# A change to a kernel

A Trainium2 kernel in raw Bass for eight cores. Each change is traced through the code before it is run; then its result is given, and at the end why.

## The inputs

From the reference program:

~~~python
kernel_name = 'mk_adj_preln_d4_adj_r2_ec4d1a'
~~~

The reference program's inputs, by name, type and shape, before any split over the cores:

~~~text
x: float32 [8, 1024, 128]
adj: int32 [8, 1024, 1024]
nodemask: float32 [8, 1024]
L0_gnn_weight: float32 [3, 128, 128]
L0_gnn_w_ih: float32 [384, 128]
L0_gnn_w_hh: float32 [384, 128]
L0_gnn_b_ih: float32 [384]
L0_gnn_b_hh: float32 [384]
L1_gnn_Wq: float32 [128, 128]
L1_gnn_Wk: float32 [128, 128]
L1_gnn_Wv: float32 [128, 128]
L1_gnn_Wo: float32 [128, 128]
L1_gnn_bo: float32 [128]
L2_gnn_W: float32 [128, 128]
L2_gnn_a: float32 [256, 1]
L3_gnn_W: float32 [128, 128]
L3_gnn_a: float32 [256, 1]
~~~

## The kernel

This version passes the check below. Parts that the changes do not touch are left out, as marked.

~~~python
from contextlib import ExitStack
from itertools import zip_longest
import concourse.bass as bass
from concourse import mybir
F32, BF16, F16, I32 = mybir.dt.float32, mybir.dt.bfloat16, mybir.dt.float16, mybir.dt.int32
ACT = mybir.ActivationFunctionType
ALU = mybir.AluOpType
P = 128
G, N, D = 8, 1024, 128
T = N // P
HALF = N // 2
TH = T // 2
LAYERS = 3
HEADS, HD = 8, 16
PAIRS = HEADS // 2
SLOT = 32
PARTS = 3
Q_BLOCKS = (0, 0, 1)
K_BLOCKS = (1, 0, 0)
ROWS = HD * len(Q_BLOCKS)
TOPS = 2
GROUP = P // 2
REST = HD * 2 * (PAIRS - 1)
TOP_UNIT = 64.0
LOW_TOP = -float(2 ** 21)
UNITS = 2 * PAIRS
ROW_BANKS, SCORE_BANKS = 3, 4
LAG = T // 2
UNIT_STEPS = T * PAIRS + LAG
AHEAD = 6
SLOPE = 0.2
EPS = 1e-5
NO_EDGE = -float(2 ** 100)
LOWEST = -3.0e38
LOW_F2 = -float(2 ** 70)
YBUFS, GBUFS = 8, 4
STEPS = 2 * T
RELUS_AHEAD = 4
TOP_AT = 5
ROW_STEPS = (9, 11, 13, 15)
BANK_STEPS = tuple(u for u in range(STEPS) if u not in ROW_STEPS)
FIRSTS = (TH, TH + 1)
NORM_FIRST = 3
WARM_START, WARM_FOLD, WARM_QKV, WARM_TOPS, WARM_AHEAD, WARM_SCORES, WARM_NORM, WARM_HALF = 21, 13, 7, 8, 2, 3, 20, 5
WARM_MAXIMA, WARM_ROWS = ((2, 2), (4, 4)), 4
WEXT = D + 3
PER_BANK = 3
STAGES = T
H_SCALE = float(2 ** 12)
PROBS = 16
OW = 132
GRU_COLS = {"ident": P, "wih_t": 3 * D, "w0_t": LAYERS * D, "whh_t": 3 * D, "bih": 3, "bhh": 3}
LATE_COLS = {"gat_wt": 2 * D, "gat_a": 4, "gat_arep": 4 * P, "wq": P + REST, "wk": P + REST, "wv": D, "wo": D,
             "wo_last": 2 * D, "bo": D, "slot_sum": P, "row_parts": 3}
def columns_of(tile, widths):
    at = 0
    for width in widths.values():
        yield tile[:, at:at + width]
        at += width
def build(nc, x, adj, adj_t, nodemask, gru_pack, late_pack, gat_w, out):
    with ExitStack() as ctx:
        def sb(name, shape, dt=F32):
            return ctx.enter_context(nc.sbuf_tensor(name, shape, dt))
        def sem(name):
            return ctx.enter_context(nc.semaphore(name))
# ... lines 66 to 104 left out
        edge01 = sb("edge01", [P, T, N], F16)
        noedge = sb("noedge", [P, T, N], BF16)
        noedge_t = sb("noedge_t", [P, T, N], BF16)
        crossed = sb("crossed", [P, T, HALF], BF16)
        stage = sb("stage", [P, STAGES, N], I32)
# ... lines 110 to 118 left out
        work = sb("work", [P, PROBS, HALF])
        q_rows = sb("q_rows", [P, PAIRS, N], F16)
        k_rows = sb("k_rows", [P, PAIRS, N], F16)
        qp = sb("qp", [P, 2, N], F16)
        kp = sb("kp", [P, 2, N], F16)
        vp = sb("vp", [P, T, HEADS, SLOT])
        rowmax = sb("rowmax", [P, 2, PAIRS, 2 * T])
        maxrest = sb("maxrest", [P, 2, 2 * TH])
        maxpart = sb("maxpart", [P, 2, 2 * TOPS * TH], F16)
        maxrow = sb("maxrow", [2 * TOPS * TH, 2, P], F16)
        pvs = stage[:, 2:4, :].rearrange("p a (b n) -> p (a b) n", b=2).bitcast(F32)
        rl = stage[:, 4, 0:HALF].bitcast(F32)
        first_hi = stage[:, 5, :].bitcast(F16).rearrange("p (i n) -> p i n", i=4)
        rcp = sb("rcp", [P, 4 * TH])
        ctxn = stage[:, 0:2, :].rearrange("p a (b n) -> p (a b) n", b=2).bitcast(F32)
        junk = h_parts[:, :, :].bitcast(BF16)
        wh = sb("wh", [P, T, OW])
        fcol = sb("fcol", [P, T, 3])
        mf2h = sb("mf2h", [P, 2, T]); mf2 = sb("mf2", [P, T]); gx = sb("gx", [P, T]); gm = sb("gm", [P, T])
        rinv = sb("rinv", [P, T])
        psum = ctx.enter_context(nc.psum_tensor("banks", [P, 8, HALF], F32))
        halves = (slice(0, HALF), slice(HALF, N))
        quarters = (slice(0, HALF // 2), slice(HALF // 2, HALF))
        def two_banks(k):
            return psum[:, k:k + 2, :].rearrange("p a b -> p (a b)")
        workn = work[:, :, :].rearrange("p (a b) n -> p a (b n)", b=2)
# ... lines 145 to 159 left out
        WH_BANKS = len(wh_banks[0])
        f1_bank, f2_bank = (4, 7), (5, 6)
        last_sums, spread = 7, (4, 5, 6, 7)
        def score_bank(u):
            n = BANK_STEPS.index(u)
            return (4, 7)[n % 2] if u < T else (4, 7, 6)[n % 3]
        def last_in_bank(u):
            return max((m for m in BANK_STEPS if m < u and score_bank(m) == score_bank(u)), default=None)
        def less_top_bank(k, half):
            return (wh_banks[k][2], f2_bank[0])[half]
        def sums(k, half):
            b = (bank_b, bank_a)[half][k][0]
            return psum[:, b:b + 2, 0:2 * OW].rearrange("p b (t c) -> p b t c", c=OW)
        gru_in, late_in = sem("gru_in"), sem("late_in")
        consts_ready, filled_s, folded, wfold_psum, wfold_ready = (
            sem(n) for n in ("consts_ready", "filled", "folded", "wfold_psum", "wfold_ready"))
        CONSTS, FILLS = 6, 14
        edge_ready, noedge_t_ready = sem("edge_ready"), sem("noedge_t_ready")
        x_in, stored = sem("x_in"), sem("stored")
        names = ("chain var_ready rstd_ready norm_ready turned hT_ready "
                 "hs_ready hnat_ready hi_ready lo_ready agg_ready aggT_ready hn_ready r_ready "
                 "n_ready z_ready rT_ready zT_ready wT_ready t_ready nT_ready h_ready back_ready "
                 "rowsq_ready sumsq_psum sumsq_saved bounded grow_ready product_ready shrink_ready weights_grown units_in "
                 "first_ready first_hi_ready rows0_ready proj_ready part1_ready rest_ready part2_ready rows_in maxpart_ready maxrow_ready rowmax_done "
                 "later_low later_rows hsum_ready crossed_in lone_psum lone_ready vsum_psum vsum_saved vsum_cut vsum_in "
                 "slot_ready slot_free v_psum v_ready score_ready prob_ready pv_done pair_saved "
                 "wh_psum wh_ready f2_ready f1_psum f1_ready fcol_saved alone_ready alone_psum alone_saved "
                 "small less_one top_ready top_psum toprow_ready lesstop_psum wsum_ready rowrelu_ready gscore_ready relu_ready arg_ready gprob_ready "
                 "gpv_step gout_ready elu_out result_ready mask_in divided ctx_in rcp_ready spread_ready last_divided wo_ready gfold_ready").split()
        S = {n: sem(n) for n in names}
        stage_in = [sem(f"stage_in{k}") for k in range(STAGES)]
        stage_used = [sem(f"stage_used{k}") for k in range(STAGES)]
        max_in = [sem(f"max_in{u}") for u in range(UNITS)]
        def row_uses(unit):
            hp, half = divmod(unit, 2)
            return [("row", unit, hp, half * TH + i, a, h) for i in range(TH) for a in range(2) for h in range(2)]
        lead_uses = row_uses(0) + [("max", 0)] + row_uses(1)[:AHEAD]
        step_uses = row_uses(1)[AHEAD:]
        for unit in range(2, UNITS):
# ... lines 199 to 201 left out
        step_uses += [("max", UNITS - 1)] + [("sum", hp) for hp in range(PAIRS - 1)]
        slot_order = lead_uses + step_uses + [("sum", PAIRS - 1), ("wo",)]
        slot_at = {u: n for n, u in enumerate(slot_order)}
        def slot_bank(n):
            return n % ROW_BANKS
        def score_at(n):
            return ROW_BANKS + n % SCORE_BANKS
        def streams(step):
            at = [(half, *divmod(step - half * LAG, T)) for half in range(2)]
            return [(half, hp, kt) for half, hp, kt in at if step >= half * LAG and hp < PAIRS]
        jobs = [(step, half, hp, kt, a) for step in range(UNIT_STEPS) for a in (0, 1) for half, hp, kt in streams(step)]
        first_job = [sum(1 for j in jobs if j[0] < step) for step in range(UNIT_STEPS + 1)]
        def unit_ends(step):
            return [2 * hp + half for half, hp, kt in streams(step) if kt == T - 1]
        FIRST_ROWS = ((0, 0, 0), (1, 0, 2), (1, 1, 1))
        LATER_ROWS = 4
        rest_bank = ((3, 7), (5, 6))
        block = ctx.enter_context(nc.Block())
        gru_loads = [(gru_s[:], gru_pack)]
        late_loads = [(late_s[:], late_pack), (gw_s[:, :, 0:D], gat_w)]
        ROW_LOADS = 2 * (len(Q_BLOCKS) + len(K_BLOCKS))
        def rows_of(eng, keys, part):
            blocks, src, dst = ((Q_BLOCKS, qp, q_rows), (K_BLOCKS, kp, k_rows))[keys]
            eng.wait_ge(S[("part1_ready", "part2_ready")[part]], 2 * (keys + 1))
            for n, p in enumerate(blocks):
                if p == part:
                    for a in range(2):
                        eng.dma_start(dst[a * GROUP + n * HD:a * GROUP + (n + 1) * HD, 1:PAIRS, :],
                                      src[a * REST // 2:(a + 1) * REST // 2, part, :]).then_inc(S["rows_in"], 16)
        @block.sync
        def _(sp):
# ... lines 233 to 235 left out
            for n in range(2 * T):
# ... lines 237 to 240 left out
                if n >= STAGES:
                    sp.wait_ge(stage_used[k], 1)
                sp.dma_start(stage[:, k, :], (adj, adj_t)[n // T][t * P:(t + 1) * P, :]).then_inc(stage_in[k], 16)
            sp.dma_start(mask_s[:, :], nodemask).then_inc(S["mask_in"], 16)
            sp.wait_ge(noedge_t_ready, T)
            for r in range(2):
                sp.dma_start(crossed[(1 - r) * GROUP:(2 - r) * GROUP, :, :], noedge_t[r * GROUP:(r + 1) * GROUP, :, HALF:N]
# ... lines 248 to 252 left out
            def contexts(hp):
                sp.wait_ge(S["divided"], hp + 1)
                for j in range(4):
                    row = (2 * hp + j % 2) * HD
                    sp.dma_start(ctx_all[row:row + HD, halves[j // 2]], ctxn[SLOT * j:SLOT * j + HD, hp, :]).then_inc(S["ctx_in"], 16)
            def maxima_in(unit):
                hp, half = divmod(unit, 2)
                sp.wait_ge(S["maxrow_ready"], unit + 1)
                for a in range(2):
                    row = a * GROUP + ROWS
                    sp.dma_start(q_rows[row:row + TOPS, hp, halves[half]],
                                 maxrow[a * TOPS * TH:(a + 1) * TOPS * TH, unit % 2, :]).then_inc(max_in[unit], 16)
            for p in range(2):
                for keys in range(2):
# ... lines 267 to 280 left out
        def _(pool):
            norms = [0]
            def deviations(*hs):
                for h in hs:
                    c = slice(h * TH, (h + 1) * TH)
                    norms[0] += 1
                    pool.wait_ge(S["var_ready"], norms[0])
                    pool.tensor_tensor(rstd[:, c], var[:, c], minus_half[:, c], ALU.pow).then_inc(S["rstd_ready"], 1)
# ... lines 289 to 300 left out
            pool.memset(top_units[:], -1.0).then_inc(filled_s, 1)
            pool.memset(vparts[:], 0.0).then_inc(filled_s, 1)
            pool.wait_ge(filled_s, 11)
            pool.memset(top_units[0:1, :], -TOP_UNIT).then_inc(filled_s, 1)
            pool.memset(vparts[:, 0, :, HD:HD + 1], float(N)).then_inc(filled_s, 1)
            pool.memset(hsum[:], 0.0).then_inc(filled_s, 1)
            pool.wait_ge(filled_s, FILLS)
            for n in range(T, 2 * T):
                k, t = n % STAGES, n % T
                pool.wait_ge(stage_in[k], 16 * (n // STAGES + 1))
                pool.tensor_scalar(noedge_t[:, t, :], stage[:, k, :], 0.0, NO_EDGE, ALU.is_le, ALU.mult
                                   ).then_inc(noedge_t_ready, 1)
            pool.wait_ge(S["sumsq_saved"], 1)
            pool.tensor_scalar(bound[:], bound[:], float(2 ** -40), None, ALU.max).then_inc(S["bounded"], 1)
            pool.wait_ge(S["bounded"], 1)
            pool.tensor_tensor(grow[:], bound[:], minus_half[:, 0:2], ALU.pow).then_inc(S["grow_ready"], 1)
            pool.wait_ge(S["grow_ready"], 1)
            pool.tensor_scalar(product[:], grow[:, 0:1], grow[:, 1:2], HD ** 0.5, ALU.mult, ALU.mult).then_inc(S["product_ready"], 1)
            deviations(0, 1)
            pool.wait_ge(S["vsum_saved"], 1)
            first, second, third = (vparts[:, p, :, 0:HD] for p in range(PARTS))
            pool.tensor_copy(first, vsum[:]).then_inc(S["vsum_cut"], 1)
            pool.wait_ge(S["vsum_cut"], 1)
            pool.tensor_tensor(vrest[:], vsum[:], first, ALU.subtract).then_inc(S["vsum_cut"], 1)
            pool.wait_ge(S["vsum_cut"], 2)
            pool.tensor_copy(second, vrest[:]).then_inc(S["vsum_cut"], 1)
            pool.wait_ge(S["vsum_cut"], 3)
            pool.tensor_tensor(third, vrest[:], second, ALU.subtract).then_inc(S["vsum_cut"], 1)
            deviations(0, 1)
            for h in range(2):
                pool.wait_ge(S["norm_ready"], 2 * T + (h + 1) * TH)
                x_h = xs[:, h * TH:(h + 1) * TH, :]
                pool.tensor_scalar(x_h, x_h, 1.0, None, ALU.subtract).then_inc(S["less_one"], 1)
            def row_relus(k):
                pool.wait_ge(S["f1_ready"], 2 * (k + 1))
                pool.wait_ge(S["fcol_saved"], WH_BANKS * (k + 1))
                for u in ROW_STEPS:
                    if u >= YBUFS:
                        pool.wait_ge(S["gprob_ready"], k * STEPS + u - YBUFS + 1)
                    pool.tensor_scalar(gy[:, u % YBUFS, :], f1row[:, halves[u // T]], fcol[:, u % T, 1:2], 0.0, ALU.add, ALU.max
                                       ).then_inc(S["rowrelu_ready"], 1)
# ... lines 342 to 345 left out
        def _(dve):
            v = nc.vector
            links = [0]
            def link(ins):
                links[0] += 1
                ins.then_inc(S["chain"], 1)
                dve.wait_ge(S["chain"], links[0])
            def chain():
                at = [0]
                def mark(ins):
                    links[0] += 1
                    ins.then_inc(S["chain"], 1)
                    at[0] = links[0]
                def before():
                    dve.wait_ge(S["chain"], at[0])
                return mark, before
            norms = [0]
            def normalise_steps(h, summed=False):
                ts = range(h * TH, (h + 1) * TH)
                c = slice(h * TH, (h + 1) * TH)
# ... lines 366 to 376 left out
                before()
                v.tensor_scalar(var[:, c], mv[:, c, 1], EPS, None, ALU.add).then_inc(S["var_ready"], 1)
                norms[0] += 1
                n = norms[0]
                yield
                dve.wait_ge(S["rstd_ready"], n)
                for t in ts:
                    v.tensor_scalar(xn[:, t, :], xs[:, t, :], mv[:, t, 0:1], rstd[:, t:t + 1],
                                    ALU.subtract, ALU.mult).then_inc(S["norm_ready"], 1)
            def normalise(*hs, summed=False):
                for _ in zip_longest(*(normalise_steps(h, summed) for h in hs)):
                    pass
            def flat(tiles, h):
                return tiles[:, h * TH:(h + 1) * TH, :].rearrange("p t d -> p (t d)")
            dve.wait_ge(x_in, 16)
            normalise(0, 1)
            for h in range(2):
                dve.wait_ge(S["norm_ready"], TH * (h + 1))
                v.tensor_scalar(hs[:, halves[h]], flat(xn, h), 0.0, H_SCALE, ALU.max, ALU.mult).then_inc(S["hs_ready"], 1)
            dve.wait_ge(gru_in, 16 * len(gru_loads))
            v.tensor_tensor(brz_s[:], bih_s[:], bhh_s[:], ALU.add).then_inc(consts_ready, 1)
            dve.wait_ge(consts_ready, 1)
            v.tensor_scalar(nbz_s[:], brz_s[:, 1:2], -1.0, None, ALU.mult).then_inc(consts_ready, 1)
            for t in range(T):
                dve.wait_ge(stage_in[t], 16)
                v.tensor_scalar(edge01[:, t, :], stage[:, t, :], 0.0, None, ALU.not_equal).then_inc(edge_ready, 1)
                if t == 0:
                    for h in range(2):
# ... lines 405 to 407 left out
            def no_edges(*ts):
                for t in ts:
                    v.tensor_scalar(noedge[:, t, :], stage[:, t, :], 0.0, NO_EDGE, ALU.is_le, ALU.mult
                                    ).then_inc(stage_used[t], 1)
            no_edges(*range(0, 4))
            v.tensor_copy(identb_s[:], ident_s[:]).then_inc(consts_ready, 1)
            v.tensor_copy(identh_s[:], ident_s[:]).then_inc(consts_ready, 1)
            v.tensor_scalar(minus_ident[:], ident_s[:], -1.0, None, ALU.mult).then_inc(consts_ready, 1)
            for l in range(LAYERS):
                for h in range(2):
                    c = halves[h]
                    if l:
                        dve.wait_ge(S["hi_ready"], 2 * l + h + 1)
                        v.scalar_tensor_tensor(out=h_lo[:, c], in0=psum[:, h, :], scalar=H_SCALE, in1=h_hi[:, c],
                                               op0=ALU.mult, op1=ALU.subtract).then_inc(S["lo_ready"], 1)
                if l == 1:
                    no_edges(*range(4, T))
                    dve.wait_ge(late_in, 16 * len(late_loads))
                    for keys in range(2):
                        v.tensor_tensor_reduce(squares[:, keys, :], w_rows[keys], w_rows[keys], 1.0, 0.0, ALU.mult, ALU.add,
                                               rowsq[:, keys:keys + 1]).then_inc(S["rowsq_ready"], 1)
                    v.tensor_scalar(minus_lows[:], ident_s[:], qmask_s, None, ALU.mult).then_inc(consts_ready, 1)
                for h in range(2):
                    c = halves[h]
# ... lines 432 to 447 left out
            for i, (keys, h, bank) in enumerate(FIRST_ROWS):
                dve.wait_ge(S["first_hi_ready"], i + 1)
                v.scalar_tensor_tensor(out=(q_rows, k_rows)[keys][:, 0, halves[h]], in0=first_hi[:, i, :], scalar=(qmask_s, kmask_s)[keys],
                                       in1=psum[:, bank, :], op0=ALU.mult, op1=ALU.add).then_inc(S["rows0_ready"], 1)
            for t in range(T):
                dve.wait_ge(stage_used[t], 1)
# ... lines 454 to 477 left out
                    v.tensor_tensor(ctxn[:, hp, :], pvs[:, hp, :], rl[:], ALU.mult).then_inc(S["slot_free"], 1)
# ... lines 479 to 487 left out
                def divide(i):
                    c = slice(i * P, (i + 1) * P)
                    dve.wait_ge(S["spread_ready"], i + 1)
                    v.tensor_tensor(ctxn[:, hp, c], pvs[:, hp, c], psum[:, spread[i], 0:P], ALU.mult).then_inc(S["last_divided"], 1)
                def add(i):
                    dve.wait_ge(S["wo_ready"], i + 1)
                    x_i = xs[:, i:T:TH, :]
                    link(v.tensor_tensor(x_i, psum[:, i, 0:2 * P].rearrange("p (h d) -> p h d", h=2), x_i, ALU.add))
                    for t in (i, i + TH):
                        last = v.bn_stats(stats[:, t, :], xs[:, t, :])
                    return last
# ... lines 499 to 503 left out
            def cut_maxima(unit):
                hp, half = divmod(unit, 2)
                tops = [rowmax[:, h, hp, :].rearrange("p (a t) -> p a t", a=2)[:, :, half * TH:(half + 1) * TH] for h in range(2)]
                rest = maxrest[:, unit % 2, :].rearrange("p (a t) -> p a t", a=2)
                parts = maxpart[:, unit % 2, :].rearrange("p (a c t) -> p a c t", a=2, c=TOPS)
                dve.wait_ge(S["slot_free"], slot_at[("row", unit, hp, half * TH + TH - 1, 1, 1)] + 1)
                link(v.scalar_tensor_tensor(out=rest, in0=tops[0], scalar=LOW_TOP, in1=tops[1], op0=ALU.max, op1=ALU.max))
                link(v.tensor_scalar(parts[:, :, 0, :], rest, 1.0 / TOP_UNIT, None, ALU.mult))
                v.scalar_tensor_tensor(out=parts[:, :, 1, :], in0=parts[:, :, 0, :], scalar=-TOP_UNIT, in1=rest,
                                       op0=ALU.mult, op1=ALU.add).then_inc(S["maxpart_ready"], 1)
# ... lines 514 to 530 left out
            def half_maximum(t, h):
                n = half_maxima[0]
                half_maxima[0] += 1
                if n >= 2:
                    dve.wait_ge(S["rowmax_done"], n - 1)
                v.tensor_tensor_reduce(junk[:, n % 2, 0:HALF], psum[:, f2_bank[h], :], noedge[:, t, halves[h]], 1.0, LOW_F2,
                                       ALU.add, ALU.max, mf2h[:, h, t:t + 1]).then_inc(S["rowmax_done"], 1)
            for k in range(2):
                def row_maxima(t):
                    for h in range(2):
                        half_maximum(t, h)
# ... lines 542 to 556 left out
                def exponent(u):
                    y = gy[:, u % YBUFS, :]
                    if u in ROW_STEPS:
                        dve.wait_ge(S["wsum_ready"], k * len(ROW_STEPS) + ROW_STEPS.index(u) + 1)
                        dve.wait_ge(S["rowrelu_ready"], k * len(ROW_STEPS) + ROW_STEPS.index(u) + 1)
                        v.tensor_tensor(y, gw_sum[:, ROW_STEPS.index(u) % 2, :], y, ALU.add).then_inc(S["arg_ready"], 1)
                        return
                    dve.wait_ge(S["gscore_ready"], k * len(BANK_STEPS) + BANK_STEPS.index(u) + 1)
                    dve.wait_ge(S["relu_ready"], k * len(BANK_STEPS) + BANK_STEPS.index(u) + 1)
                    v.scalar_tensor_tensor(out=y, in0=psum[:, score_bank(u), :], scalar=fcol[:, u % T, 2:3], in1=y,
                                           op0=ALU.add, op1=ALU.add).then_inc(S["arg_ready"], 1)
                def masked_row(u):
                    half, t = u // T, u % T
                    dve.wait_ge(S["lesstop_psum"], 2 * k + half + 1)
                    if u in ROW_STEPS[2:]:
                        dve.wait_ge(S["arg_ready"], k * STEPS + u - 3)
                    v.scalar_tensor_tensor(out=gw_sum[:, ROW_STEPS.index(u) % 2, :], in0=noedge_t[:, t, halves[half]],
                                           scalar=fcol[:, t, 2:3], in1=psum[:, less_top_bank(k, half), :],
                                           op0=ALU.add, op1=ALU.add).then_inc(S["wsum_ready"], 1)
# ... lines 576 to 651 left out
        def _(act):
            a = nc.scalar
            def turn_in(k, banks=(0, 1), hs=(0, 1)):
                for h in hs:
                    act.wait_ge(S["turned"], 2 * k + h + 1)
                    a.activation(hT[:, h * HALF:(h + 1) * HALF], psum[:, banks[h], :], ACT.Relu).then_inc(S["hT_ready"], 1)
# ... lines 658 to 700 left out
            def part(keys, h, p):
                out = (qp, kp)[keys][0:REST, p, halves[h]]
                act.wait_ge(S[("proj_ready", "rest_ready")[p]], 2 * keys + h + 1)
                a.copy(out, psum[0:REST, rest_bank[keys][h], :]).then_inc(S[("part1_ready", "part2_ready")[p]], 1)
            act.wait_ge(noedge_t_ready, T)
            for i, (keys, h, bank) in enumerate(FIRST_ROWS):
                act.wait_ge(S["first_ready"], i + 1)
                if keys:
                    a.activation(first_hi[:, i, :], psum[:, bank, :], ACT.Identity, bias=kunit_s).then_inc(S["first_hi_ready"], 1)
                else:
                    a.copy(first_hi[:, i, :], psum[:, bank, :]).then_inc(S["first_hi_ready"], 1)
            act.wait_ge(S["v_psum"], 2)
            a.copy(vp[:, :, :, 0:HD], two_banks(5).rearrange("p (t h d) -> p t h d", t=T, h=HEADS)).then_inc(S["v_ready"], 1)
            n = len(FIRST_ROWS)
            act.wait_ge(S["first_ready"], n + 1)
# ... lines 716 to 725 left out
                for h in range(2):
                    part(keys, h, 1)
            act.wait_ge(S["vsum_psum"], 1)
            a.copy(vsum[:], psum[0:1, LATER_ROWS, 0:D].rearrange("p (h d) -> p h d", h=HEADS)).then_inc(S["vsum_saved"], 1)
            def save(unit):
                hp, half = divmod(unit, 2)
                rows = slice(half * GROUP, (half + 1) * GROUP)
                act.wait_ge(S["pv_done"], hp * T + half * LAG + T)
                a.copy(pvs[rows, hp, :], psum[rows, 7, :]).then_inc(S["pair_saved"], 1)
            a.activation(exp_first[:], nbz_s[:], ACT.Exp)
            act.wait_ge(S["shrink_ready"], 1)
            for n, (step, half, hp, kt, _) in enumerate(jobs):
                if step >= 2 and n == first_job[step]:
                    for unit in unit_ends(step - 2):
                        save(unit)
                act.wait_ge(S["score_ready"], n + 1)
                if n >= PROBS:
                    act.wait_ge(S["pv_done"], jobs[n - PROBS][0] + 1)
                a.activation(work[:, n % PROBS, :], psum[:, score_at(n), :], ACT.Exp, scale=shrink[:]).then_inc(S["prob_ready"], 1)
            save(UNITS - 1)
            act.wait_ge(S["alone_psum"], 1)
            a.copy(alone_row[:], psum[0:1, 7, :].bitcast(BF16)).then_inc(S["alone_saved"], 1)
            for k in range(2):
                def projected(b):
                    tiles = slice(b * PER_BANK, min((b + 1) * PER_BANK, T))
                    n = tiles.stop - tiles.start
                    return tiles, psum[:, wh_banks[k][b], 0:n * WEXT].rearrange("p (t c) -> p t c", c=WEXT)
                def columns(b):
                    act.wait_ge(S["wh_psum"], WH_BANKS * k + b + 1)
                    tiles, o = projected(b)
                    a.copy(fcol[:, tiles, :], o[:, :, D:WEXT]).then_inc(S["fcol_saved"], 1)
                def states(b):
                    tiles, o = projected(b)
                    a.copy(wh[:, tiles, 0:D], o[:, :, 0:D]).then_inc(S["wh_ready"], 1)
                def f1_row(h):
                    act.wait_ge(S["f1_psum"], 2 * k + h + 1)
                    a.copy(f1row[:, halves[h]], psum[:, f1_bank[h], :]).then_inc(S["f1_ready"], 1)
                def relu(u):
                    if u >= YBUFS:
                        act.wait_ge(S["gprob_ready"], k * STEPS + u - YBUFS + 1)
                    a.activation(gy[:, u % YBUFS, :], f1row[:, halves[u // T]], ACT.Relu, bias=fcol[:, u % T, 1:2]
                                 ).then_inc(S["relu_ready"], 1)
                def top_rows(half):
                    act.wait_ge(S["top_psum"], 2 * k + half + 1)
                    a.copy(top_row[:, halves[half]], psum[0:PARTS, bank_a[k][1], :].bitcast(BF16)[:, 0:HALF]
                           ).then_inc(S["toprow_ready"], 1)
# ... lines 772 to 813 left out
        def _(pe):
            mm = nc.tensor.matmul
            def keep_warm(n, bank, source=edge01[:, 0, :]):
                for _ in range(n):
                    mm(psum[:, bank, :], source[:, 0:P], source[:, 0:HALF], start=True, stop=True)
            def turn_out(k, banks=(0, 1), hs=(0, 1)):
                for h in hs:
                    for t in range(TH):
                        pe.wait_ge(S["norm_ready"], k * T + h * TH + t + 1)
                        last = nc.tensor.transpose(psum[:, banks[h], t * P:(t + 1) * P], xn[:, h * TH + t, :], ident_s[:])
                    last.then_inc(S["turned"], 1)
# ... lines 825 to 831 left out
            def tiles_of(h):
                return range(h * TH, (h + 1) * TH)
            def natural(l, h):
                pe.wait_ge(S["h_ready"], 2 * (l - 1) + h + 1)
                for t in range(TH):
                    last = nc.tensor.transpose(psum[:, h, t * P:(t + 1) * P],
                                               hT[:, (h * TH + t) * P:(h * TH + t + 1) * P], ident_s[:])
                return last
            def state_gates(h):
                for gate in range(2):
                    mm(psum[:, 4 + 2 * gate + h, :], whh_s[:, gate * D:(gate + 1) * D], hT[:, halves[h]], start=True, stop=False)
            def aggregate(l, sources, targets):
                for m, ready in ((h_hi, "hi_ready"), (h_lo, "lo_ready")):
                    for s in sources:
                        pe.wait_ge(S[ready], 2 * l + s // TH + 1)
                        if l == 0:
                            pe.wait_ge(edge_ready, s + 1)
                        for h in targets:
                            last = mm(psum[:, 2 + h, :], m[:, s * P:(s + 1) * P], edge01[:, s, halves[h]],
                                      start=(m is h_hi and s == 0), stop=(m is h_lo and s == T - 1))
                return last
            def input_gates(l, h):
                c = halves[h]
                pe.wait_ge(S["lo_ready"], 2 * l + h + 1)
                mm(psum[:, h, :], whh_s[:, 2 * D:3 * D], hT[:, c], start=True, stop=True).then_inc(S["hn_ready"], 1)
                pe.wait_ge(S["aggT_ready"], 2 * l + h + 1)
                mm(psum[:, 4 + h, :], wfold_s[:, l, 0:D], aggT[:, c], start=False, stop=True).then_inc(S["r_ready"], 1)
                mm(psum[:, 2 + h, :], wfold_s[:, l, 2 * D:3 * D], aggT[:, c], start=True, stop=True).then_inc(S["n_ready"], 1)
                mm(psum[:, 6 + h, :], wfold_s[:, l, D:2 * D], aggT[:, c], start=False, stop=True).then_inc(S["z_ready"], 1)
            for l in range(LAYERS):
                if l == 0:
# ... lines 863 to 884 left out
            def lone_rows(h):
                for t in range(T):
                    pe.wait_ge(noedge_t_ready, t + 1)
                    last = mm(psum[0:PARTS, 5 - h, :], ones_b[:], noedge_t[:, t, halves[h]], start=(t == 0), stop=(t == T - 1))
                last.then_inc(S["lone_psum"], 1)
# ... lines 890 to 902 left out
            def slots_free(n):
                before = [m for m in range(n) if slot_bank(m) == slot_bank(n)]
                if before:
                    pe.wait_ge(S["slot_free"], before[-1] + 1)
            def row_product(use):
                _, unit, hp, t, a, h = use
                rows = slice(a * GROUP, a * GROUP + ROWS)
                return mm(psum[:, slot_bank(slot_at[use]), :], q_rows[rows, hp, t * P:(t + 1) * P],
                          k_rows[rows, hp, halves[h]], start=True, stop=True)
            def fill(use):
# ... lines 913 to 921 left out
                elif kind == "sum":
                    pe.wait_ge(S["pair_saved"], 2 * use[1] + 2)
                    last = mm(psum[:, bank, :], slotsum_s[:], pvs[:, use[1], :], start=True, stop=True)
                last.then_inc(S["slot_ready"], 1)
            def project(*ts):
                rows = (PAIRS - 1) * 2 * HD
                if ts[0] == 0:
                    pe.wait_ge(S["slot_free"], slot_at[("sum", PAIRS - 2)] + 1)
                    pe.wait_ge(S["ctx_in"], 16 * 4 * (PAIRS - 1))
                    pe.wait_ge(S["prob_ready"], len(jobs))
                for t in ts:
                    mm(psum[:, t % TH, t // TH * P:(t // TH + 1) * P], ctx_all[0:rows, t * P:(t + 1) * P], wo_s[0:rows, :],
                       start=(t < TH), stop=False, skip_group_check=True)
            def project_last():
                hp = PAIRS - 1
                project(0, 1, 2)
                pe.wait_ge(S["pair_saved"], UNITS)
                for i in range(TH):
                    last = mm(psum[:, last_sums, 4 * i:4 * (i + 1)], pvs[:, hp, i * P:(i + 1) * P], slotsum_s[:, 0:P:SLOT],
                              start=True, stop=True)
                last.then_inc(S["slot_ready"], 1)
                project(3, 4, 5)
                pe.wait_ge(S["rcp_ready"], 1)
                for i in range(TH):
                    mm(psum[:, spread[i], 0:P], rl[:, i * P:(i + 1) * P], ident_s[:],
                       start=True, stop=True).then_inc(S["spread_ready"], 1)
                project(6, 7)
                for i in range(TH):
                    pe.wait_ge(S["last_divided"], i + 1)
                    for h in range(2):
                        last = mm(psum[:, i, h * P:(h + 1) * P], ctxn[:, hp, i * P:(i + 1) * P], wo_last_s[:, h, :],
                                  start=False, stop=True, skip_group_check=True)
                    last.then_inc(S["wo_ready"], 1)
            def values(h):
                for t in range(TH):
                    last = mm(psum[:, 5 + h, t * P:(t + 1) * P], hT[:, (h * TH + t) * P:(h * TH + t + 1) * P],
                              wv_s[:], start=True, stop=True)
                last.then_inc(S["v_psum"], 1)
            def mask(n):
                _, half, hp, kt, a = jobs[n]
                if n >= SCORE_BANKS:
                    pe.wait_ge(S["prob_ready"], n - SCORE_BANKS + 1)
                for r in range(2):
                    rows, cols = slice(r * GROUP, (r + 1) * GROUP), slice((r ^ half) * GROUP, ((r ^ half) + 1) * GROUP)
                    edges = (noedge_t[rows, kt, halves[0]], crossed[rows, kt, :])[half]
                    mm(psum[cols, score_at(n), :], identb_s[rows, rows], edges, start=True, stop=False, skip_group_check=True)
            def score(n):
                _, half, hp, kt, a = jobs[n]
                rows = slice(a * GROUP, a * GROUP + ROWS + TOPS)
                mm(psum[:, score_at(n), :], k_rows[rows, hp, kt * P:(kt + 1) * P], q_rows[rows, hp, halves[half]],
                   start=False, stop=True, skip_group_check=True).then_inc(S["score_ready"], 1)
            def context(step):
                pe.wait_ge(S["prob_ready"], first_job[step + 1])
                if step == 0:
                    pe.wait_ge(S["vsum_in"], 16)
                ns = range(first_job[step], first_job[step + 1])
                for n in ns:
                    _, half, hp, kt, a = jobs[n]
                    if kt == 0:
                        if hp:
                            pe.wait_ge(S["pair_saved"], 2 * hp + half - 1)
                        j = 2 * half + a
                        mm(psum[SLOT * j:SLOT * (j + 1), 7, :], vsum_rows[:, 2 * hp + a, :], lone[:, halves[half]],
                           start=True, stop=False, skip_group_check=True)
                for n in ns:
                    _, half, hp, kt, a = jobs[n]
                    j = 2 * half + a
                    last = mm(psum[SLOT * j:SLOT * (j + 1), 7, :], vp[:, kt, 2 * hp + a, :], work[:, n % PROBS, :],
                              start=False, stop=(kt == T - 1), skip_group_check=True)
                last.then_inc(S["pv_done"], 1)
            pe.wait_ge(S["weights_grown"], 2)
            for i, (keys, h, bank) in enumerate(FIRST_ROWS):
# ... lines 994 to 1000 left out
            def later_rows():
                mm(psum[:, LATER_ROWS, :], w_rows[0][:, 0:P], hT[:, halves[1]], start=True, stop=False, skip_group_check=True
                   ).then_inc(S["first_ready"], 1)
            def later_low():
                n = len(FIRST_ROWS)
                pe.wait_ge(S["first_hi_ready"], n + 1)
                mm(psum[:, LATER_ROWS, :], minus_lows[:], first_hi[:, n, :], start=False, stop=True, skip_group_check=True
                   ).then_inc(S["later_low"], 1)
            def project_rest(keys, h):
                if keys:
                    pe.wait_ge(S["v_ready"], 1)
                mm(psum[0:REST, rest_bank[keys][h], :], w_rows[keys][:, P:P + REST], hT[:, halves[h]], start=True, stop=False,
                   skip_group_check=True).then_inc(S["proj_ready"], 1)
            def rest_low(keys):
                for h in range(2):
                    pe.wait_ge(S["part1_ready"], 2 * keys + h + 1)
                    mm(psum[0:REST, rest_bank[keys][h], :], minus_ident[0:REST, 0:REST], (qp, kp)[keys][0:REST, 0, halves[h]],
                       start=False, stop=True, skip_group_check=True).then_inc(S["rest_ready"], 1)
            def value_sums():
                pe.wait_ge(S["later_rows"], 1)
                pe.wait_ge(S["hsum_ready"], 2)
                for h in range(2):
                    last = mm(psum[0:1, LATER_ROWS, 0:D], hsum[:, h:h + 1], wv_s[:], start=(h == 0), stop=(h == 1))
                last.then_inc(S["vsum_psum"], 1)
            rows = iter(lead_uses)
            def next_rows(n):
                for _ in range(n):
                    fill(next(rows))
# ... lines 1029 to 1054 left out
            keep_warm(WARM_SCORES, 7)
            todo = step_uses[:last_max] + [("turn",)] + step_uses[last_max:]
            for step in range(UNIT_STEPS):
                for half, hp, kt in streams(step):
                    if kt == 0 and half and not hp:
                        pe.wait_ge(S["crossed_in"], 16 * 2)
                    if kt == 0:
                        pe.wait_ge(max_in[2 * hp + half], 16 * 2)
                ns = list(range(first_job[step], first_job[step + 1]))
                for turn in range(2):
                    rows = []
                    while todo and len(rows) < 2:
                        if todo[0][0] == "sum" and step < T * todo[0][1] + LAG + T + 2:
                            break
                        use = todo.pop(0)
                        if use[0] == "turn":
                            break
                        if use[0] == "row":
                            rows.append(use)
                        else:
                            fill(use)
                            if use[0] == "sum":
                                break
                    a = 1 - rows[0][4] if rows else turn
                    now = [n for n in ns if jobs[n][4] == a]
                    if not todo and len(ns) == 2:
                        now = ns if turn == 0 else []
                    if rows and rows[0] == row_uses(2)[0]:
                        pe.wait_ge(S["rows_in"], 16 * ROW_LOADS)
                        pe.wait_ge(S["units_in"], 16 * 2 * (PAIRS - 1))
                    for n in now:
                        mask(n)
                    for i in range(2):
                        if i < len(rows):
                            slots_free(slot_at[rows[i]])
                            row_product(rows[i]).then_inc(S["slot_ready"], 1)
                        if i < len(now):
                            score(now[i])
                    if step and turn:
                        context(step - 1)
            context(UNIT_STEPS - 1)
            project_last()
            pe.wait_ge(S["alone_ready"], 1)
            for t in range(T):
                last = nc.tensor.transpose(psum[0:1, 7, :].bitcast(BF16)[:, t * P:(t + 1) * P], alone_col[:, t:t + 1], identb_s[:])
            last.then_inc(S["alone_psum"], 1)
            keep_warm(WARM_NORM, 4)
            for k in range(2):
                a_banks = bank_a[k]
                def less_rows(bank, rows):
                    return mm(psum[:, bank, :], minus_s[0:rows.shape[0], :], rows, start=False, stop=True, skip_group_check=True)
                def columns_of(f, bank, h):
                    return mm(psum[:, bank, :], warep_s[:, k, f, :], hT[:, halves[h]], start=True, stop=(f == 1), skip_group_check=True)
                def f2_of(h):
                    pe.wait_ge(S["hT_ready"], 2 * (2 + k) + h + 1)
                    columns_of(1, f2_bank[h], h).then_inc(S["f2_ready"], 1)
                def f1_of(h):
                    pe.wait_ge(S["alone_saved"], 1)
                    columns_of(0, f1_bank[h], h)
                    less_rows(f1_bank[h], alone_row[:, halves[h]]).then_inc(S["f1_psum"], 1)
                def states_of(ts):
                    for t in ts:
                        b = wh_banks[k][t // PER_BANK]
                        last = mm(psum[:, b, t % PER_BANK * WEXT:(t % PER_BANK + 1) * WEXT], hT[:, t * P:(t + 1) * P],
                                  gw_s[:, k, :], start=True, stop=True)
                        if t % PER_BANK == PER_BANK - 1 or t == T - 1:
                            last.then_inc(S["wh_psum"], 1)
# ... lines 1122 to 1159 left out
                def continue_rows():
                    pe.wait_ge(S["wh_ready"], WH_BANKS * (k + 1))
                    keep_warm(WARM_ROWS, wh_banks[k][2])
                def top_rows(half):
                    pe.wait_ge(S["top_ready"], 2 * k + half + 1)
                    for i in range(TH):
                        last = nc.tensor.transpose(psum[0:PARTS, a_banks[1], :].bitcast(BF16)[:, i * P:(i + 1) * P],
                                                   top_parts[:, half * TH + i, :], identb_s[:])
                    last.then_inc(S["top_psum"], 1)
# ... lines 1169 to 1175 left out
                for u in range(STEPS):
# ... lines 1177 to 1184 left out
                    if u == T:
                        pe.wait_ge(S["wsum_ready"], k * len(ROW_STEPS) + sum(m < T for m in ROW_STEPS))
                    o = sums(k, half)
                    for i in range(TH):
# ... lines 1189 to 1191 left out
def kernel(x, adj, nodemask, L0_gnn_weight, L0_gnn_w_ih, L0_gnn_w_hh, L0_gnn_b_ih, L0_gnn_b_hh,
# ... lines 1193 to 1196 left out
    def by_row(w):
        pairs = w.reshape(D, PAIRS, 2, HD)
        first = np.zeros((D, 2, GROUP), w.dtype)
        first[:, :, :ROWS] = np.tile(pairs[:, 0], (1, 1, ROWS // HD))
        rest = pairs[:, 1:].transpose(0, 2, 3, 1)
        return np.concatenate([first.reshape(D, P), rest.reshape(D, REST)], axis=1)
    def row_parts():
        o = np.zeros((2, GROUP, 3), f32)
        for i, blocks in enumerate((Q_BLOCKS, K_BLOCKS)):
            for n, p in enumerate(blocks):
                o[:, n * HD:(n + 1) * HD, i] = -p
        o[:, ROWS:ROWS + TOPS, 1] = 1
        o[:, ROWS:ROWS + TOPS, 2] = -TOP_UNIT, -1
        return o.reshape(P, 3)
    def last_rows(w):
        o = np.zeros((2, 2, 2, SLOT, D), w.dtype)
        for b in range(2):
            o[b, b, :, :HD] = w.reshape(PAIRS, 2, HD, D)[PAIRS - 1]
        return o.reshape(2, P, D).transpose(1, 0, 2)
# ... lines 1216 to 1223 left out
    late = {"gat_wt": np.stack([np.asarray(L2_gnn_W).T, np.asarray(L3_gnn_W).T], axis=1),
            "gat_a": np.stack([a.T for a in gat_a], axis=1),
            "gat_arep": np.repeat(np.stack([a.T for a in gat_a], axis=1)[..., None], P, axis=3),
            "wq": by_row(np.asarray(L1_gnn_Wq)), "wk": by_row(np.asarray(L1_gnn_Wk)), "wv": np.asarray(L1_gnn_Wv),
            "wo": np.asarray(L1_gnn_Wo), "wo_last": last_rows(np.asarray(L1_gnn_Wo)),
            "bo": np.repeat(np.asarray(L1_gnn_bo)[None, :], P, axis=0), "slot_sum": slot_sum, "row_parts": row_parts()}
    def side_by_side(parts, widths):
        return np.concatenate([parts[name].reshape(P, width) for name, width in widths.items()], axis=1)
# ... lines 1232 to 1240 left out
    for name, a in arrays.items():
# ... lines 1242 to 1244 left out
        args.append(nc.dram_tensor("in_" + name, shape, mybir.dt.from_np(a.dtype), kind="ExternalInput").ap())
    out = nc.dram_tensor("out", (P, T, D), F32, kind="ExternalOutput").ap()
# ... lines 1247 to 1250 left out
~~~

## The check

Each version is built for the chip and then run in the instruction-level simulator with its race detector on. The run must end, and the outputs must be finite and agree with the reference within bounds. A version can fail by a data race, a semaphore race, a deadlock, NaN or inf, wrong values, a read of memory that it has not written, or a refusal by the build. The simulator fills memory that was never written with NaN and refuses most reads of bytes that still belong to an earlier tile.

## Change 1, to the kernel above

~~~diff
--- before.py
+++ after.py
@@ -27,6 +27,7 @@
 ROW_BANKS, SCORE_BANKS = 3, 4
 LAG = T // 2
 UNIT_STEPS = T * PAIRS + LAG
+CUT_EVERY, VALUES_LATE = 2, 2
 AHEAD = 6
 SLOPE = 0.2
 EPS = 1e-5
@@ -129,6 +130,10 @@
         pvs = stage[:, 2:4, :].rearrange("p a (b n) -> p (a b) n", b=2).bitcast(F32)
         rl = stage[:, 4, 0:HALF].bitcast(F32)
         first_hi = stage[:, 5, :].bitcast(F16).rearrange("p (i n) -> p i n", i=4)
+        keeps = (stage[:, 6:8, :], edge01[:, T - 4:T, :].rearrange("p (a b) n -> p a (b n)", b=2).bitcast(I32))
+        work_bits = work[:, :, :].bitcast(I32)
+        def keep_at(k):
+            return keeps[k // 2][:, k % 2, :]
         rcp = sb("rcp", [P, 4 * TH])
         ctxn = stage[:, 0:2, :].rearrange("p a (b n) -> p (a b) n", b=2).bitcast(F32)
         junk = h_parts[:, :, :].bitcast(BF16)
@@ -182,7 +187,7 @@
                  "rowsq_ready sumsq_psum sumsq_saved bounded grow_ready product_ready shrink_ready weights_grown units_in "
                  "first_ready first_hi_ready rows0_ready proj_ready part1_ready rest_ready part2_ready rows_in maxpart_ready maxrow_ready rowmax_done "
                  "later_low later_rows hsum_ready crossed_in lone_psum lone_ready vsum_psum vsum_saved vsum_cut vsum_in "
-                 "slot_ready slot_free v_psum v_ready score_ready prob_ready pv_done pair_saved "
+                 "slot_ready slot_free v_psum v_ready score_ready prob_ready cut_ready caps_ready pv_done pair_saved "
                  "wh_psum wh_ready f2_ready f1_psum f1_ready fcol_saved alone_ready alone_psum alone_saved "
                  "small less_one top_ready top_psum toprow_ready lesstop_psum wsum_ready rowrelu_ready gscore_ready relu_ready arg_ready gprob_ready "
                  "gpv_step gout_ready elu_out result_ready mask_in divided ctx_in rcp_ready spread_ready last_divided wo_ready gfold_ready").split()
@@ -211,6 +216,13 @@
             return [(half, hp, kt) for half, hp, kt in at if step >= half * LAG and hp < PAIRS]
         jobs = [(step, half, hp, kt, a) for step in range(UNIT_STEPS) for a in (0, 1) for half, hp, kt in streams(step)]
         first_job = [sum(1 for j in jobs if j[0] < step) for step in range(UNIT_STEPS + 1)]
+        cuts = [n for n, (step, half, hp, kt, a) in enumerate(jobs) if step % CUT_EVERY == 0 and LAG <= step < T * PAIRS and a == 0]
+        def contexts_at(step):
+            if step < VALUES_LATE:
+                return []
+            if step < UNIT_STEPS - 3:
+                return [step - VALUES_LATE]
+            return [step - 2, step - 1] if step == UNIT_STEPS - 3 else [step - 1]
         def unit_ends(step):
             return [2 * hp + half for half, hp, kt in streams(step) if kt == T - 1]
         FIRST_ROWS = ((0, 0, 0), (1, 0, 2), (1, 1, 1))
@@ -310,6 +322,11 @@
                 pool.wait_ge(stage_in[k], 16 * (n // STAGES + 1))
                 pool.tensor_scalar(noedge_t[:, t, :], stage[:, k, :], 0.0, NO_EDGE, ALU.is_le, ALU.mult
                                    ).then_inc(noedge_t_ready, 1)
+            def caps(*ks):
+                for k in ks:
+                    pool.tensor_scalar(keep_at(k), noedge_t[:, 2 * k, :], 0.0, None, ALU.is_ge).then_inc(S["caps_ready"], 1)
+            pool.wait_ge(noedge_t_ready, T)
+            caps(0, 1)
             pool.wait_ge(S["sumsq_saved"], 1)
             pool.tensor_scalar(bound[:], bound[:], float(2 ** -40), None, ALU.max).then_inc(S["bounded"], 1)
             pool.wait_ge(S["bounded"], 1)
@@ -317,6 +334,7 @@
             pool.wait_ge(S["grow_ready"], 1)
             pool.tensor_scalar(product[:], grow[:, 0:1], grow[:, 1:2], HD ** 0.5, ALU.mult, ALU.mult).then_inc(S["product_ready"], 1)
             deviations(0, 1)
+            caps(2, 3)
             pool.wait_ge(S["vsum_saved"], 1)
             first, second, third = (vparts[:, p, :, 0:HD] for p in range(PARTS))
             pool.tensor_copy(first, vsum[:]).then_inc(S["vsum_cut"], 1)
@@ -326,6 +344,12 @@
             pool.tensor_copy(second, vrest[:]).then_inc(S["vsum_cut"], 1)
             pool.wait_ge(S["vsum_cut"], 3)
             pool.tensor_tensor(third, vrest[:], second, ALU.subtract).then_inc(S["vsum_cut"], 1)
+            pool.wait_ge(S["caps_ready"], T // 2)
+            for n in cuts:
+                _, half, hp, kt, a = jobs[n]
+                probs = work_bits[:, n % PROBS, :]
+                pool.wait_ge(S["prob_ready"], n + 1)
+                pool.tensor_tensor(probs, probs, keep_at(kt // 2)[:, halves[half]], ALU.mult).then_inc(S["cut_ready"], 1)
             deviations(0, 1)
             for h in range(2):
                 pool.wait_ge(S["norm_ready"], 2 * T + (h + 1) * TH)
@@ -735,8 +759,8 @@
             a.activation(exp_first[:], nbz_s[:], ACT.Exp)
             act.wait_ge(S["shrink_ready"], 1)
             for n, (step, half, hp, kt, _) in enumerate(jobs):
-                if step >= 2 and n == first_job[step]:
-                    for unit in unit_ends(step - 2):
+                if step > VALUES_LATE and n == first_job[step]:
+                    for unit in unit_ends(step - VALUES_LATE - 1):
                         save(unit)
                 act.wait_ge(S["score_ready"], n + 1)
                 if n >= PROBS:
@@ -961,6 +985,8 @@
                 _, half, hp, kt, a = jobs[n]
                 if n >= SCORE_BANKS:
                     pe.wait_ge(S["prob_ready"], n - SCORE_BANKS + 1)
+                if n in cuts:
+                    return
                 for r in range(2):
                     rows, cols = slice(r * GROUP, (r + 1) * GROUP), slice((r ^ half) * GROUP, ((r ^ half) + 1) * GROUP)
                     edges = (noedge_t[rows, kt, halves[0]], crossed[rows, kt, :])[half]
@@ -969,9 +995,12 @@
                 _, half, hp, kt, a = jobs[n]
                 rows = slice(a * GROUP, a * GROUP + ROWS + TOPS)
                 mm(psum[:, score_at(n), :], k_rows[rows, hp, kt * P:(kt + 1) * P], q_rows[rows, hp, halves[half]],
-                   start=False, stop=True, skip_group_check=True).then_inc(S["score_ready"], 1)
+                   start=(n in cuts), stop=True, skip_group_check=True).then_inc(S["score_ready"], 1)
             def context(step):
                 pe.wait_ge(S["prob_ready"], first_job[step + 1])
+                cut = sum(n < first_job[step + 1] for n in cuts)
+                if cut:
+                    pe.wait_ge(S["cut_ready"], cut)
                 if step == 0:
                     pe.wait_ge(S["vsum_in"], 16)
                 ns = range(first_job[step], first_job[step + 1])
@@ -1064,7 +1093,7 @@
                 for turn in range(2):
                     rows = []
                     while todo and len(rows) < 2:
-                        if todo[0][0] == "sum" and step < T * todo[0][1] + LAG + T + 2:
+                        if todo[0][0] == "sum" and step < T * todo[0][1] + LAG + T + VALUES_LATE + 1:
                             break
                         use = todo.pop(0)
                         if use[0] == "turn":
@@ -1090,8 +1119,9 @@
                             row_product(rows[i]).then_inc(S["slot_ready"], 1)
                         if i < len(now):
                             score(now[i])
-                    if step and turn:
-                        context(step - 1)
+                    if turn:
+                        for late in contexts_at(step):
+                            context(late)
             context(UNIT_STEPS - 1)
             project_last()
             pe.wait_ge(S["alone_ready"], 1)
~~~

### Trace

1. Hunks in order.
- Constants: `CUT_EVERY, VALUES_LATE = 2, 2`.
- `keeps` views `stage[:, 6:8, :]` and `edge01[:, T - 4:T, :]` as I32. `work_bits` views `work` as I32.
- Two semaphores: `cut_ready`, `caps_ready`.
- `cuts` lists jobs without a mask; `contexts_at` is the new schedule of `context`.
- Pool: `caps(0, 1)` before the `sumsq_saved` wait, `caps(2, 3)` after the second `deviations`, and a loop over `cuts` after `vsum_cut`.
- ACT: `save` is one step later.
- PE: `mask` returns early for a cut, `score` gets `start=(n in cuts)`, and `context` waits for `cut_ready`.
- PE loop: the `sum` threshold grows by one, and `context` calls come from `contexts_at`.

2. Shapes. `edge01[:, 4:8, :]` is [128, 4, 1024] F16; the rearrange gives [128, 2, 2048] F16, and the bitcast [128, 2, 1024] I32. `stage[:, 6:8, :]` is already [128, 2, 1024] I32. `keep_at(0..3)` gives stage rows 6 and 7, then edge01 rows 4-5 and 6-7. No bytes are allocated. Every start is 4-byte aligned.

3. Is stage 6 or 7 still in use when `caps(0, 1)` writes? DVE reads it for `edge01` and `noedge`; `stage_used` gates the second load on SP; Pool reads that load for n = 14 and 15, increments `noedge_t_ready`, and now does `pool.wait_ge(noedge_t_ready, T)` with T = 8. That value is reached only by the eight Pool instructions. The other printed views, `ctxn` (0:2), `pvs` (2:4), `rl` (4) and `first_hi` (5), miss rows 6 and 7. The wait also covers the Pool read of `noedge_t`, including across Q7 cores.

4. Are edge01 rows 4 to 7 still needed by `aggregate` when `caps(2, 3)` writes? All three layers read them. The printed post-attention `deviations` pairs with `norm_ready` at `2 * T + ...`, so it is the third normalisation and the one before `caps(2, 3)` is the second, after the GRU. It waits `var_ready` up to 4. Those statistics need GRU outputs, which depend on the last aggregates; PE matmuls complete in order. Part of the chain is left out (normalise_steps). The default `keep_warm` source is `edge01[:, 0, :]`, row 0 only. No printed later reader touches rows 4 to 7.

5. Which jobs are cut? Steps 4, 6, ..., 30 with a = 0: 14 steps, two streams each, 28 jobs. At step 4 the streams are half 0 kt 4 and half 1 kt 0; at step 30, half 0 kt 6 and half 1 kt 2. kt is always even because LAG = 4, so `keep_at(kt // 2)` matches `noedge_t[:, 2 * k, :]`.

6. Does the keep have the layout of the mask? Half 0 adds `noedge_t[rows, kt, halves[0]]` to the same partitions. Half 1 uses `crossed`, whose partition groups were swapped by DMA and are swapped back by `cols`. Both therefore add `noedge_t[p, kt, halves[half]]` to partition p, and the Pool slice is `keep_at(kt // 2)[:, halves[half]]`. An edge is stored as 0 * NO_EDGE = -0.0, and -0.0 >= 0 is true, so keep = 1; a missing edge gives 0.

7. Is the I32 product right? The Trainium skill's GPSIMD Engine Reference says that the 32-bit integer add is exact and that the ordinary elementwise path computes in fp32. If the product goes through fp32, bits near 2^30 round to multiples of 64: an error of 32 in a mantissa of 2^23, about 4e-6 relative. That is harmless to a probability. A zero keep gives integer 0, which is 0.0 as F32. If an uncut exponent reaches +inf, bits 0x7F800000 times 0 are still 0, where an F32 product would give NaN. For a column without edges, the clamp at LOW_TOP can make such an inf; its keep is zero throughout. Such an inf exists in `work` only between ACT and Pool. Whether the check objects to an intermediate inf there is not settled by the code.

8. PSUM flags. A cut bank receives no mask matmul, so `score` must start its group: `start=(n in cuts)` is True, over all 128 partitions and 512 columns. Per the PSUM page, `first_mm` clears the `has_written` bits of the whole bank on the quadrants it writes, and overwrites its own output. For other jobs the masks still start. The early return in `mask` stands after `pe.wait_ge(S["prob_ready"], n - SCORE_BANKS + 1)`, so bank reuse keeps its wait.

9. Can `context` read uncut probabilities? `context(4)` has `first_job[5]` = 12, and cuts below 12 are jobs 8 and 9, so it waits `cut_ready` 2. Pool waits `prob_ready` 9 and 10 for these. `context(35)` waits 28, the final count. ACT overwrites slot n % 16 only after `pv_done` reaches `jobs[n - PROBS][0] + 1`, which follows the `cut_ready` wait. Example: job 24 (step 8) overwrites job 8 (step 4) after `context(4)`, issued at PE step 6. This orders ACT, Pool, PE and ACT again.

10. Context coverage. Steps 0 and 1 give none; steps 2 to 32 give contexts 0 to 30; step 33 gives 31 and 32; step 34 gives 33; step 35 gives 34; the final call gives 35. Each occurs once, in order, so `pv_done` counts match. At step 33 the context of 32 waits for `prob_ready` 122, whose scores are already issued.

11. Do the later saves deadlock? Unit 0 ends at step 7; ACT saves it at step 10, waiting `pv_done` 8, which is `context(7)` at PE step 9. `context(8)`, at PE step 10 turn 1, waits `pair_saved` 1. PE scores at step 10 before that need only earlier probabilities and ACT reaches the save without `context(8)`. For unit 5: it ends at 27, is saved at ACT step 30 after `context(27)` (PE step 29), and `context(28)` at PE step 30 waits `pair_saved` 6. Unit 6 ends at 31, is saved at ACT step 34, and needs `context(31)` from PE step 33. The last unit is saved after the loop, needing `context(35)`. No cycle appears.

12. The sums: thresholds become 15, 23, 31. Sum 2 at step 31 waits `pair_saved` 6, saved at ACT step 30. While a sum blocks, `rows` is empty and `a = turn`; all rows lie before the sums, so their pairing is undisturbed. Steps 32 to 35 have an empty `todo` and issue both jobs in turn 0. The body of `fill` is partly left out.

13. Does Pool block anything? Before its loop it completes `vsum_cut`, which `context(0)` needs through `vsum_in`. Inside the loop it waits only on `prob_ready`; ACT reaches job n with contexts of earlier steps, whose cuts Pool has already passed. The next `deviations` is post-attention work. `caps_ready` totals 4 = T // 2. `cut_ready` and `caps_ready` each have one incrementing engine.

14. Pool operands are all in SBUF, so the PSUM ban does not apply. The in-place product has identical input and output ranges. The semaphore total remains below the 256 on the core, of which some are reserved.

15. Weighing: no printed line yields a race, a cycle or a wrong mask. The riskiest access is Pool's in-place write of `work`, closed by `pe.wait_ge(S["cut_ready"], cut)`. Residual doubt lies in intermediate inf values and in unseen aliases of the reused rows. A pass is expected.

Verdict before the run: it passes the check (chance of passing: 81 in 100).

### Result

The version produced NaN or inf.

~~~text
NonfiniteError: dt.float32@banks_set+1536:[[4096, 128], [1, 512]]_acted has 10880 nonfinite elements, 16.6015625%
~~~

## Trying a fix

Step 7 names the fault. `banks_set+1536` is bank 3, where `score_at` puts job 8, the first cut. 10880 is 85 times 128, which fits 85 edgeless columns across 128 partitions. The repair must give those columns a harmless maximum; `cut_maxima` serves both cut and masked jobs.

~~~diff
--- before.py
+++ after.py
@@ -533,4 +533,5 @@
                 dve.wait_ge(S["slot_free"], slot_at[("row", unit, hp, half * TH + TH - 1, 1, 1)] + 1)
                 link(v.scalar_tensor_tensor(out=rest, in0=tops[0], scalar=LOW_TOP, in1=tops[1], op0=ALU.max, op1=ALU.max))
+                link(v.scalar_tensor_tensor(out=rest, in0=rest, scalar=LOW_TOP, in1=rest, op0=ALU.not_equal, op1=ALU.mult))
                 link(v.tensor_scalar(parts[:, :, 0, :], rest, 1.0 / TOP_UNIT, None, ALU.mult))
                 v.scalar_tensor_tensor(out=parts[:, :, 1, :], in0=parts[:, :, 0, :], scalar=-TOP_UNIT, in1=rest,
~~~

An edgeless column now has maximum zero, so its cut exponent is the plain scaled score, likely finite. Pool then zeroes it, and in masked jobs NO_EDGE still does. Other columns keep their maxima. The added `link` keeps its own count and allocates nothing. An unmasked score far above a column's masked maximum could still overflow in a later cut job, and left-out aliases could hide a second fault; a pass is more likely. Chance of passing: 77 in 100.

The patched version passed the check.

The pass confirms that the infinities came from columns whose clamped maximum is LOW_TOP. The patch cures the fault for the check and keeps the cuts. It costs one DVE instruction and one `chain` wait per unit. The lines that fill `rowmax` are left out, but the added instruction changes only entries equal to `LOW_TOP`, so the pass itself shows that the failing columns reach the clamp; that these are the edgeless ones is inferred. A column with edges still has no bound if an unmasked score far exceeds its masked maximum. The patched version was not run on a chip.

## Why change 1 failed

Before the change the mask matmuls put NO_EDGE = -2^100 into the bank, which swamped the +2^21 left by subtracting LOW_TOP, so `ACT.Exp` gave 0. A cut drops that protection, and the check rejects the activation's value before Pool's `ALU.mult`.

A chip probably takes no harm (not run): the infinity's bits 0x7F800000, read as I32, are finite and times 0 give 0, natively or through fp32.

On a chip. Only the checker objects to this; by the code and the pages no harm to the result on a chip follows (not run).

The trace in hindsight. Step 7 found the cause and let it go: it called the intermediate infinity "not settled by the code", and step 15 kept it as residual doubt under a pass. The check lists NaN or inf as a failure of its own, beside the demand that the outputs be finite, so an intermediate infinity should have been weighed as a likely failure.

What was left unchecked is whether such a column really occurs. The kernel's `lone` rows, added in `context` with `vsum_rows`, point to edgeless queries being provided for. The size of the exponent was never formed: subtracting LOW_TOP adds 2^21 to the score, far above what an fp32 `Exp` can take unless `shrink` is tiny, which was not examined.

The other counts hold on a recount: 12 for `first_job[5]`, 28 cuts, 122 for `first_job[33]`, thresholds 15, 23 and 31. The patched version keeps the later schedule, the Pool loop, the reused rows and the cut flags, and passes, so the run bears out steps 8 to 13 as a whole, though it tests none of them alone.

To carry over. When a mask moves from before an exponential to a multiplication after it, bound the unmasked exponent for every entry that the mask used to suppress: in queries that have no edges, and where a masked-out score exceeds the maximum over the edges. A simulator that rejects non-finite values on the way fails the activation even if a later product zeroes them.
